# A change to a kernel

A Trainium2 kernel in raw Bass. Each change is traced through the code before it is run; then its result is given, and at the end why.

## The inputs

From the reference program:

~~~python
kernel_name = 'mk_cond_resid_d2_seqx_r4_f5b6bb'
~~~

The reference program's inputs, by name, type and shape:

~~~text
x: float32 [16, 256, 256]
cond_1024: float32 [16, 256]
L0_cond_Wx: float32 [256, 1024]
L0_cond_Wh: float32 [256, 1024]
L0_cond_b: float32 [1024]
L1_cond_base_up: float32 [256, 256]
L1_cond_base_down: float32 [256, 256]
L1_cond_ln_gamma: float32 [256]
L1_cond_ln_beta: float32 [256]
L1_cond_W1: float32 [256, 256]
L1_cond_bias1: float32 [256]
L1_cond_W2: float32 [256, 8192]
L1_cond_bias2: float32 [8192]
~~~

## The kernel

This version passes the check below. Parts that the changes do not touch are left out, as marked.

~~~python
from contextlib import ExitStack
import concourse.bass as bass
from concourse import mybir
F32 = mybir.dt.float32
ALU = mybir.AluOpType
ACT = mybir.ActivationFunctionType
AX = mybir.AxisListType
B, T, D, H = 16, 256, 256, 256
G = 4
P = 128
NQ, NM, C = 4, 2, 32
TB = 8
NBLK = T // TB
RANK = 8
GC = 3 * C
OC = NM * C
ZW = NM * GC + OC
OG = NM
XQ = NQ
XW = G * H // XQ
LN_EPS = 1e-5
QUARTERS = (1, 2, 0, 3)
W_STEPS = 5
EARLY = 3
N_PIECES = 8
PIECES = ((0, 0, 0, 2, 2, 4, 5, 7, 8), (0, 1, 2, 3, 4, 5, 6, 7, 8), (0, 1, 2, 3, 4, 5, 6, 7, 8))
EVACUATE_AT = (1, 3, 5, 7)
N_X = 4
WARM_UP = 4
def lstm_adapter(nc, x, cond, Wx, Wh, b, base_up, base_down, gamma, beta, W1, bias1, W2, bias2, out):
    ctx = ExitStack()
    with ctx:
        def sb(name, shape):
            return ctx.enter_context(nc.sbuf_tensor(name, shape, F32))
        def psum(name):
            return ctx.enter_context(nc.psum_tensor(name, [P, 512], F32))
        def sem(name):
            return ctx.enter_context(nc.semaphore(name))
        ident = sb("ident", [P, P])
        zeros = sb("zeros", [P, P])
        ones = sb("ones", [P, P])
        gelu_0 = sb("gelu_0", [1, 1])
# ... lines 43 to 45 left out
        b_row = sb("b_row", [1, G * H])
        wx = sb("wx", [P, NM, G * H])
        wh = sb("wh", [P, NM, G * H])
        b_all = sb("b_all", [P, G * H])
        down_raw = sb("down_raw", [P, NM, D])
        down = sb("down", [P, NM, D])
        up_raw = sb("up_raw", [P, NM, D])
        up_t = sb("up_t", [P, 2, D])
        a1_t = sb("a1_t", [P, D])
# ... lines 55 to 64 left out
        c_t = sb("c_t", [P, 2, B])
        w1 = sb("w1", [P, 2, D])
        b1_col = sb("b1_col", [P, 2])
        hid_win = sb("hid_win", [P, 2, 3 * B])
        w2_tiles = [sb(f"w2_{n}", [P, 2, D * RANK]) for n in range(3)]
        w2 = {q: w2_tiles[n % 3] for n, q in enumerate(QUARTERS)}
        b2_row = sb("b2_row", [2, 4, D * RANK])
        w_tmp = sb("w_tmp", [P, 2, D])
        x_nat = [sb(f"x_nat{i}", [P, D]) for i in range(2)]
        x_t = [sb(f"x_t{i}", [P, NM, P]) for i in range(N_X)]
        proj = [sb(f"proj{i}", [P, G * H]) for i in range(2)]
        seed = [sb(f"seed{i}", [P, TB, ZW]) for i in range(2)]
        h_first = sb("h_first", [P, NM, B])
        gates = [[sb(f"gates{i}_{m}", [P, 4 * B]) for m in range(NM)] for i in range(2)]
        gate_o = sb("gate_o", [P, NM * B])
        prod = [sb(f"prod{m}", [P, 2 * B]) for m in range(NM)]
        h_t = [sb(f"h_t{i}", [P, NM, TB, 32]) for i in range(2)]
        xp = [sb(f"xp{i}", [P, NM, P]) for i in range(2)]
        xp_early = [sb(f"xp_early{i}", [P, NM, P]) for i in range(EARLY)]
        lanes = range(2)
        u_own = [sb(f"u_own{i}", [P, P]) for i in lanes]
        v_own = [sb(f"v_own{i}", [P, P]) for i in lanes]
        act_t = [sb(f"act_t{i}", [P, 2, P]) for i in lanes]
        y_t = sb("y_t", [P, NM, P])
        y_nat = [[sb(f"y_nat{lane}_{i}", [P, D]) for i in range(2)] for lane in lanes]
        z_bank = [psum(f"z{m}") for m in range(NM)]
        o_bank = psum("z_o")
        aux = psum("aux")
        out_bank = psum("out_bank")
        x_bank = [psum(f"x_bank{i}") for i in range(2)]
        tanc_bank = psum("tanc")
        tanc = [tanc_bank[:, 0:B], o_bank[:, 2 * OC:2 * OC + B]]
        zt = [z_bank[m][:, GC:2 * GC] for m in range(NM)]
        zt_o = o_bank[:, OC:2 * OC]
        mid_bank, up_bank = (aux, x_bank[0]), (out_bank, x_bank[1])
        consts_made = sem("consts_made")
        zeroed = sem("zeroed")
        w_loaded = {n: sem(f"{n}_loaded") for n in
                    ("wx_if", "wx_og", "wh", "b", "down", "up", "ln", "cond", "w1", "b2row")}
        w2_loaded = [sem(f"w2_loaded{q}") for q in range(4)]
        wx_ready, wh_ready = sem("wx_ready"), sem("wh_ready")
# ... lines 106 to 108 left out
        bits_set = sem("bits_set")
        seeds_zeroed = sem("seeds_zeroed")
        h0_psum = sem("h0_psum")
        ln_step, ln_pow = sem("ln_step"), sem("ln_pow")
        cond_t_psum, cond_t_ready = sem("cond_t_psum"), sem("cond_t_ready")
        hidden_psum, hidden_ready = sem("hidden_psum"), sem("hidden_ready")
        up_psum, up_ready = sem("up_psum"), sem("up_ready")
        w_psum, w_copied = sem("w_psum"), sem("w_copied")
        wt_psum, wt_ready = sem("wt_psum"), sem("wt_ready")
        x_loaded = [sem(f"x_loaded{i}") for i in range(2)]
        xt_psum, xt_ready = sem("xt_psum"), sem("xt_ready")
        xz_psum, xz_ready = sem("xz_psum"), sem("xz_ready")
        seed_loaded = [sem(f"seed_loaded{i}") for i in range(2)]
        both = range(NM)
        seeded = [sem(f"seeded{m}") for m in both]
        seeded_o, zo_ready, gate_o_ready = sem("seeded_o"), sem("zo_ready"), sem("gate_o_ready")
        z_ready = [sem(f"z_ready{m}") for m in both]
        gates_ready = [sem(f"gates_ready{m}") for m in both]
        prod_ready = [sem(f"prod_ready{m}") for m in both]
        cell_ready = [sem(f"cell_ready{m}") for m in both]
        tanc_ready = [sem(f"tanc_ready{m}") for m in both]
        turned = [sem(f"turned{m}") for m in both]
        turned_o = sem("turned_o")
        ht_ready = [sem(f"ht_ready{m}") for m in both]
        xp_ready = sem("xp_ready")
        u_psum, u_ready = ([sem(f"{n}{i}") for i in lanes] for n in ("u_psum", "u_ready"))
# ... lines 135 to 140 left out
        def gate_cols(t, gate):
            quadrants = t[:, :].rearrange("p (j n) -> p j n", n=ZW)
            if gate == 2:
                return quadrants[:, :, NM * GC:ZW].rearrange("p j (m c) -> p m j c", c=C)
            place = {0: 0, 1: 1, 3: 2}[gate]
            return quadrants[:, :, 0:NM * GC].rearrange("p j (m g c) -> p g m j c", m=NM, c=C)[:, place]
        class Blk:
            def __init__(self, it, par, shift=0):
                self.k = it * 2 + par + shift
                self.par, self.turn, self.p = self.k % 2, self.k // 2, par
            def plus(self, n):
                return Blk(0, 0, self.k + n)
            def at_least(self, n):
                return self.k >= n
            def exists(self):
                return 0 <= self.k < NBLK
        def schedule(one_block):
            for pair in range(NBLK // 2):
                for par in range(2):
                    one_block(Blk(pair, par), pair < NBLK // 2 - 1)
        class Job:
            def __init__(self, blk, lane):
                self.blk, self.lane = blk, lane
                self.seq = blk.plus(-EARLY) if lane == 0 else blk
                self.xp = xp[blk.par] if lane == 0 else xp_early[blk.k]
        def follower(k):
            return Job(k.plus(-1), 0) if k.at_least(EARLY + 1) else None
        def early(k):
            n = k.k - (NBLK - 2)
            return Job(Blk(0, 0, n), 1) if 0 <= n < EARLY else None
        def deferred(k):
            return k.plus(-1).k < NBLK - 2
        end = Blk(NBLK // 2, 0)
        last, last_early = follower(end), early(end)
        @block.sync
        def _(sp):
            def load_x(f):
                first = f.k * TB
                if f.at_least(2):
                    sp.wait_ge(xt_psum, f.k - 1)
                sp.dma_start(x_nat[f.par][:, :], x[:, first:first + TB, :]).then_inc(x_loaded[f.par], 16)
            def load_seed(f):
                consumed = f.k * TB - TB
                if f.at_least(2):
                    for gone in (*seeded, seeded_o):
                        sp.wait_ge(gone, consumed)
                else:
                    sp.wait_ge(seeds_zeroed, f.k + 1)
                sp.wait_ge(xz_ready, f.k * XQ + XQ)
                for j in range(NQ):
                    sp.dma_start(seed[f.par][32 * j:32 * j + B, :, :], proj[f.par][:, ZW * j:ZW * (j + 1)])\
                      .then_inc(seed_loaded[f.par], 16)
            def store_y(a):
                first = a.blk.k * TB
                sp.wait_ge(y_copied[a.lane], a.seq.k + 1)
                sp.dma_start(out[:, first:first + TB, :], y_nat[a.lane][a.seq.par][:, :])\
                  .then_inc(stored[a.lane][a.seq.par], 16)
            by_half = "(m p) n -> p m n"
            def load_cols(dst, src, lo, src_lo, n, name):
                sp.dma_start(dst[:, :, lo:lo + n], src.rearrange(by_half, m=NM)[:, :, src_lo:src_lo + n])\
                  .then_inc(w_loaded[name], 16)
            w2_q = W2.rearrange("(k p) (q n) -> q p k n", p=P, q=4)
            def load_w2(q):
                sp.dma_start(w2[q][:, :, :], w2_q[q]).then_inc(w2_loaded[q], 16)
            load_x(Blk(0, 0))
            sp.dma_start(b_row[:, :], b.rearrange("(a n) -> a n", a=1)).then_inc(w_loaded["b"], 16)
            load_cols(wx, Wx, 0, 0, 2 * H, "wx_if")
            load_cols(wx, Wx, 2 * H, 2 * H, 2 * H, "wx_og")
            sp.dma_start(c_in[:, :], cond).then_inc(w_loaded["cond"], 16)
            load_cols(wh, Wh, 2 * H, 3 * H, H, "wh")
            load_cols(wh, Wh, 0, 0, 2 * H, "wh")
            load_cols(wh, Wh, 3 * H, 2 * H, H, "wh")
            load_x(Blk(0, 1))
            sp.dma_start(c_gamma[:, :], gamma.partition_broadcast(B)).then_inc(w_loaded["ln"], 16)
            sp.dma_start(c_beta[:, :], beta.partition_broadcast(B)).then_inc(w_loaded["ln"], 16)
            load_seed(Blk(0, 0))
            load_x(Blk(0, 0, 2))
            sp.dma_start(w1[:, :, :], W1.rearrange("(k p) n -> p k n", p=P)).then_inc(w_loaded["w1"], 16)
            sp.dma_start(b1_col[:, :], bias1.rearrange("(k p) -> p k", p=P),
                         allow_slow_non_contiguous=True).then_inc(w_loaded["w1"], 16)
            load_cols(up_raw, base_up, 0, 0, D, "up")
            load_w2(QUARTERS[0])
            load_seed(Blk(0, 1))
            load_cols(down_raw, base_down, 0, 0, D, "down")
            def one_block(k, front):
                if k.plus(3).exists():
                    load_x(k.plus(3))
                if not k.at_least(1):
                    load_w2(QUARTERS[1])
                if front:
                    load_seed(k.plus(2))
                if not k.at_least(1):
                    load_w2(QUARTERS[2])
                if not k.at_least(2) and k.k == 1:
                    sp.wait_ge(w_psum, 1)
                    load_w2(QUARTERS[3])
                done = follower(k.plus(-1))
                if done and done.seq.exists():
                    store_y(done)
                if early(k):
                    store_y(early(k))
            schedule(one_block)
            store_y(follower(Blk(NBLK // 2 - 1, 1)))
            store_y(last_early)
            store_y(last)
            for lane, jobs in enumerate((NBLK - EARLY, EARLY)):
                for i in range(2):
                    sp.wait_ge(stored[lane][i], 16 * ((jobs + 1 - i) // 2))
        @block.scalar
        def _(act):
            act.wait_ge(zeroed, 1)
            act.activation(gelu_0[:, :], zeros[0:1, 0:1], ACT.Gelu)
            def evacuate_x(f):
                act.wait_ge(xt_psum, f.k + 1)
                if f.at_least(N_X):
                    act.wait_ge(xp_ready, (f.k - N_X + 1) * 2)
                act.activation(x_t[f.k % N_X][:, :, :],
                               aux[:, 0:NM * P].rearrange("p (m t) -> p m t", m=NM), ACT.Copy,
                               scale=2.0).then_inc(xt_ready, 1)
            def seed_bank(buf, s, m):
                act.activation(z_bank[m][:, 0:GC], seed[buf][:, s, GC * m:GC * (m + 1)], ACT.Copy)\
                   .then_inc(seeded[m], 1)
            def seed_o(buf, s):
                act.activation(o_bank[:, 0:OC], seed[buf][:, s, NM * GC:ZW], ACT.Copy).then_inc(seeded_o, 1)
            def gelu_mid(a):
                act.wait_ge(mid_psum[a.lane], a.seq.k + 1)
                if a.seq.at_least(1):
                    act.wait_ge(out_psum[a.lane], a.seq.k)
                act.activation(act_t[a.lane][:, :, :],
                               mid_bank[a.lane][:, 0:2 * P].rearrange("p (l t) -> p l t", l=2),
                               ACT.Gelu).then_inc(act_ready[a.lane], 1)
            def copy_y(a):
                act.wait_ge(y_psum[a.lane], a.seq.k + 1)
                if a.seq.at_least(2):
                    act.wait_ge(stored[a.lane][a.seq.par], a.seq.turn * 16)
                act.activation(y_nat[a.lane][a.seq.par][:, :], up_bank[a.lane][:, 0:D], ACT.Copy).then_inc(y_copied[a.lane], 1)
            def make_weights(k, s):
                if k == 0 and s == 3:
                    act.wait_ge(w_loaded["w1"], 32)
                    act.wait_ge(hidden_psum, 1)
                    for i in range(2):
                        act.activation(hid_win[:, i, B:2 * B], aux[:, i * B:(i + 1) * B], ACT.Gelu,
                                       bias=b1_col[:, i:i + 1]).then_inc(hidden_ready, 1)
                if k == 0 and s in (4, 5):
                    act.wait_ge(up_psum, s - 3)
                    act.activation(up_t[:, s - 4, :], out_bank[:, 0:D], ACT.Copy).then_inc(up_ready, 1)
                if 0 <= (k - 1) * TB + s < 4 * W_STEPS and ((k - 1) * TB + s) % W_STEPS == W_STEPS - 1:
                    n = ((k - 1) * TB + s) // W_STEPS
                    q = QUARTERS[n]
                    act.wait_ge(w_psum, n + 1)
                    src = out_bank[:, 0:D]
                    if q == 0:
                        ins = act.activation(a1_t[:, :], src, ACT.Copy)
                    elif q == 1:
                        ins = act.activation(w_tmp[:, 0, :], src, ACT.Copy)
                    elif q == 2:
                        ins = act.activation(w_tmp[:, 1, :], src, ACT.Copy, scale=0.5)
                    else:
                        ins = act.activation(b2_t[:, :], src, ACT.Copy)
                    ins.then_inc(w_copied, 1)
                if k == 2 and s in (2, 6):
                    n = s // 4
                    act.wait_ge(wt_psum, n + 1)
                    act.activation((b1_w, a2_w)[n][:, :, :], aux[:, 0:2 * P].rearrange("p (l t) -> p l t", l=2),
                                   ACT.Copy).then_inc(wt_ready, 1)
            def double_g(t, lo, ready):
                act.activation(t[:, :, lo:lo + H], t[:, :, lo:lo + H], ACT.Copy, scale=2.0).then_inc(ready, 1)
            evacuate_x(Blk(0, 0))
            act.wait_ge(w_loaded["wx_og"], 16)
            double_g(wx, 3 * H, wx_ready)
            evacuate_x(Blk(0, 1))
            act.wait_ge(w_loaded["wh"], 48)
            double_g(wh, 2 * H, wh_ready)
            act.wait_ge(bits_set, 1)
            act.wait_ge(seed_loaded[0], 16 * NQ)
            for m in both:
                seed_bank(0, 0, m)
            seed_o(0, 0)
            def one_block(k, front):
                a, e, done = follower(k), early(k), follower(k.plus(-1))
                for s in range(TB):
                    n = k.k * TB + (s + 1)
                    more = s < TB - 1 or front or k.p == 0
                    ahead, s_next = (k, s + 1) if s < TB - 1 else (k.plus(1), 0)
                    def gates_of(m):
                        act.wait_ge(turned[m], n)
                        act.activation(gates[s % 2][m][:, 0:3 * B].rearrange("p (g b) -> p g b", b=B),
                                       zt[m].rearrange("p (g c) -> p g c", c=C)[:, :, 0:B], ACT.Tanh,
                                       scale=0.25).then_inc(gates_ready[m], 1)
                    def tanh_o():
                        act.wait_ge(turned_o, n)
                        act.activation(gate_o[:, :].rearrange("p (m b) -> p m b", b=B),
                                       zt_o.rearrange("p (m c) -> p m c", c=C)[:, :, 0:B], ACT.Tanh,
                                       scale=0.25).then_inc(gate_o_ready, 1)
                    def tanh_cell(m):
                        act.wait_ge(cell_ready[m], n)
                        act.activation(tanc[m], gates[(s + 1) % 2][m][:, 3 * B:4 * B], ACT.Tanh,
                                       scale=0.5).then_inc(tanc_ready[m], 1)
                    gates_of(0)
                    gates_of(1)
                    tanh_o()
                    tanh_cell(0)
                    if more:
                        act.wait_ge(gates_ready[0], n)
                        seed_bank(ahead.par, s_next, 0)
                    tanh_cell(1)
                    if more:
                        act.wait_ge(gates_ready[1], n)
                        seed_bank(ahead.par, s_next, 1)
                        act.wait_ge(gate_o_ready, n)
                        act.wait_ge(ht_ready[1], n + 1)
                        seed_o(ahead.par, s_next)
                    if s == TB - 2 and (front or k.p == 0):
                        ahead = k.plus(1)
                        act.wait_ge(seed_loaded[ahead.par], (ahead.turn + 1) * (16 * NQ))
                    if s == 0 and not k.at_least(1):
                        evacuate_x(k.plus(2))
                    if not k.at_least(EARLY + 1):
                        make_weights(k.k, s)
                    if s == 2 and e:
                        gelu_mid(e)
                    if s == 3 and a:
                        gelu_mid(a)
                    if s == (4 if deferred(k) else 0) and done and done.seq.exists():
                        copy_y(done)
                    if s == 7 and e:
                        copy_y(e)
                    if s == (6 if a else 7) and k.plus(3).exists():
                        evacuate_x(k.plus(3))
            schedule(one_block)
            copy_y(follower(Blk(NBLK // 2 - 1, 1)))
            gelu_mid(last_early)
            gelu_mid(last)
# ... lines 374 to 376 left out
        def _(pe):
            def transpose_x(f, halves):
                if 0 in halves:
                    pe.wait_ge(x_loaded[f.par], (f.turn + 1) * 16)
                for m in halves:
                    ins = pe.transpose(aux[:, m * P:(m + 1) * P], x_nat[f.par][:, m * P:(m + 1) * P], ident[:, :])
                if 1 in halves:
                    ins.then_inc(xt_psum, 1)
            def project(f, pieces):
                for i in pieces:
                    q, kc = i // 2, i % 2
                    if i == 0:
                        pe.wait_ge(xt_ready, f.k + 1)
                    if kc == 0 and not f.at_least(1):
                        if q == 0:
                            pe.wait_ge(w_loaded["wx_if"], 16)
                        if q == 1:
                            pe.wait_ge(b_ready, 3)
                        if q == 2:
                            pe.wait_ge(w_loaded["wx_og"], 16)
                        if q == 3:
                            pe.wait_ge(wx_ready, 1)
                    if kc == 0 and (f.at_least(1) or q >= 2):
                        pe.wait_ge(xz_ready, f.k * XQ + (q - 1))
                    ins = pe.matmul(x_bank[q % 2][:, 0:XW], x_t[f.k % N_X][:, kc, :], wx[:, kc, q * XW:(q + 1) * XW],
                                    start=(kc == 0), stop=(kc == 1))
                    if kc == 1:
                        ins.then_inc(xz_psum, 1)
            def down_rank(a):
                if a.lane == 0 and a.seq.at_least(1):
                    pe.wait_ge(v_ready[0], a.seq.k)
                pe.wait_ge(wt_ready, 2)
                pe.wait_ge(xp_ready, a.blk.k * 2 + 2)
                for m in both:
                    ins = pe.matmul(mid_bank[a.lane][:, 0:P], a2_w[:, m, :], a.xp[:, m, :],
                                    start=(m == 0), stop=(m == 1))
                ins.then_inc(u_psum[a.lane], 1)
            def down_full(a, parts):
                for i in parts:
# ... lines 416 to 420 left out
                    cols = slice(l * P, (l + 1) * P)
                    lhs, rhs = ((down[:, part, cols], a.xp[:, part, :]) if part < 2 else
                                (b2_t[:, cols], u_own[a.lane][:, :]))
                    ins = pe.matmul(mid_bank[a.lane][:, cols], lhs, rhs, start=(part == 0), stop=(part == 2))
                    if i == 5:
                        ins.then_inc(mid_psum[a.lane], 1)
            def up_rank(a):
                pe.wait_ge(act_ready[a.lane], a.seq.k + 1)
                for l in range(2):
                    ins = pe.matmul(mid_bank[a.lane][:, 0:P], b1_w[:, l, :], act_t[a.lane][:, l, :],
                                    start=(l == 0), stop=(l == 1))
                ins.then_inc(v_psum[a.lane], 1)
# ... lines 433 to 468 left out
            def transpose_y(a, halves):
                if 0 in halves:
                    pe.wait_ge(y_ready[a.lane], a.seq.k + 1)
                for m in halves:
                    ins = pe.transpose(up_bank[a.lane][:, m * P:(m + 1) * P], y_t[:, m, :], ident[:, :])
                if 1 in halves:
                    ins.then_inc(y_psum[a.lane], 1)
            def make_weights(k, s):
# ... lines 477 to 482 left out
                if k == 0 and s == 3:
                    pe.wait_ge(w_loaded["w1"], 32)
                    pe.wait_ge(cond_t_ready, 1)
                    for i in range(2):
# ... lines 487 to 490 left out
                if k == 0 and s in (4, 5):
                    if s == 4:
                        pe.wait_ge(w_loaded["up"], 16)
                    else:
                        pe.wait_ge(up_ready, 1)
# ... lines 496 to 499 left out
                if 0 <= (k - 1) * TB + s < 4 * W_STEPS:
                    n, i = divmod((k - 1) * TB + s, W_STEPS)
                    q = QUARTERS[n]
                    if n == 0 and i == 0:
                        pe.wait_ge(w_loaded["b2row"], 32)
                        pe.wait_ge(window_made, 1)
                        pe.wait_ge(hidden_ready, 2)
# ... lines 507 to 537 left out
            transpose_x(Blk(0, 0), both)
            pe.wait_ge(w_loaded["b"], 16)
            for i, bank in enumerate((out_bank, x_bank[1])):
                pe.matmul(bank[:, :], ones[0:1, :], b_row[0:1, i * 2 * H:(i + 1) * 2 * H],
                          start=True, stop=True).then_inc(b_psum, 1)
            project(Blk(0, 0), range(N_PIECES))
            pe.wait_ge(w_loaded["cond"], 16)
            for m in both:
                ins = pe.transpose(out_bank[:, m * B:(m + 1) * B], c_in[:, m * P:(m + 1) * P], ident[0:B, 0:B])
# ... lines 547 to 550 left out
            def one_block(k, front):
# ... lines 552 to 554 left out
                for s in range(TB):
# ... lines 556 to 563 left out
                    for i, (kc, m) in enumerate(order):
                        if kc not in [other[0] for other in order[:i]]:
                            pe.wait_ge(ht_ready[kc], n)
                        if kc == 0:
                            pe.wait_ge(seeded_o if m == OG else seeded[m], n)
                        gates_of = wh[:, kc, :].rearrange("p (g u) -> p g u", g=G)
                        for j in range(NQ):
                            rows = slice(32 * j, 32 * j + B)
                            if m == OG:
                                dst = o_bank[rows, 0:OC].rearrange("p (m c) -> p m c", m=NM)
                                rhs = gates_of[:, G - 1, :].rearrange("p (m u) -> p m u", m=NM)[:, :, C * j:C * (j + 1)]
                            else:
                                unit = m * P + C * j
                                dst = z_bank[m][rows, 0:GC].rearrange("p (g c) -> p g c", c=C)
                                rhs = gates_of[:, 0:G - 1, unit:unit + C]
                            ins = pe.matmul(dst, h_prev[:, kc, :], rhs, start=False, stop=(kc == 1),
                                            skip_group_check=True)
                        if kc == 1:
                            ins.then_inc(zo_ready if m == OG else z_ready[m], 1)
                    if done and done.seq.exists():
                        if deferred(k) and s in (3, 4):
                            transpose_y(done, (s - 3,))
                    if s == 7 and not front and k.p == 1:
                        pe.wait_ge(v_ready[1], last_early.seq.k)
                        down_rank(last_early)
                    if s in x_steps and k.plus(3).exists():
                        if not k.at_least(1):
                            pe.wait_ge(hidden_ready, 2)
                        if k.at_least(EARLY - 1) and not k.at_least(EARLY):
                            pe.wait_ge(wt_ready, 2)
                        if a and s == x_steps[0]:
                            pe.wait_ge(v_ready[0], a.seq.k + 1)
                        transpose_x(k.plus(3), [m for m in both if x_steps[m] == s])
                    if a:
# ... lines 598 to 605 left out
                        if front and s in (5, 6, 7):
                            up_full(a, range(2 * s - 10, 2 * s - 8))
                        if not front and s >= 5:
                            up_rows(a, (("l0",), ("l1",), ("v", "x0", "x1"))[s - 5], whole=(s == 7))
                    if e:
                        if s == 0:
                            pe.wait_ge(xz_ready, NBLK * XQ)
                            down_rank(e)
                        if s in (1, 2):
# ... lines 615 to 619 left out
                    if front:
                        if not k.at_least(1):
                            if s == 0:
                                transpose_x(f, both)
                            if s < 2:
                                project(Blk(0, 1), range(4 + 2 * s, 6 + 2 * s))
                        project(f, range(pieces[s], pieces[s + 1]))
                    if not k.at_least(EARLY + 1):
                        make_weights(k.k, s)
            schedule(one_block)
            down_full(last_early, range(6))
            down_rank(last)
            up_rank(last_early)
            down_full(last, range(6))
            up_rows(last_early, ("l0", "x0", "x1"))
            up_rank(last)
            up_rows(last_early, ("l1", "v"), whole=True)
            up_rows(last, ("l0", "x0", "x1", "l1", "v"), whole=True)
        @block.vector
        def _(dve):
            def evacuate_projection(f, q):
                dve.wait_ge(xz_psum, f.k * XQ + (q + 1))
                if q == 0 and f.at_least(2):
                    dve.wait_ge(seed_loaded[f.par], f.turn * (16 * NQ))
                units = "p (m j c) -> p m j c"
                dve.tensor_tensor(gate_cols(proj[f.par], q), x_bank[q % 2][:, 0:XW].rearrange(units, m=NM, c=C),
                                  b_all[:, q * XW:(q + 1) * XW].rearrange(units, m=NM, c=C), ALU.add)\
                   .then_inc(xz_ready, 1)
            def mask(bank, dst, done):
                dve.tensor_tensor(dst[:, :].rearrange("p (b t) -> p b t", b=B),
                                  bank[:, 0:P].rearrange("p (b t) -> p b t", b=B),
                                  own_row[:, :].unsqueeze(2).to_broadcast([P, B, TB]), ALU.mult).then_inc(done, 1)
            def mask_u(a):
                dve.wait_ge(u_psum[a.lane], a.seq.k + 1)
                mask(mid_bank[a.lane], u_own[a.lane], u_ready[a.lane])
            def mask_v(a):
                dve.wait_ge(v_psum[a.lane], a.seq.k + 1)
                mask(mid_bank[a.lane], v_own[a.lane], v_ready[a.lane])
            def add_residual(a):
                dve.wait_ge(out_psum[a.lane], a.seq.k + 1)
                dve.tensor_tensor(y_t[:, :, :], a.xp[:, :, :],
                                  up_bank[a.lane][:, 0:NM * P].rearrange("p (m t) -> p m t", m=NM), ALU.add)\
                   .then_inc(y_ready[a.lane], 1)
# ... lines 663 to 671 left out
            dve.wait_ge(b_ready, 3)
            for q in range(XQ):
                evacuate_projection(Blk(0, 0), q)
            dve.wait_ge(h0_psum, 1)
            for m in both:
                dve.tensor_scalar(h_first[:, m, :], out_bank[:, m * B:(m + 1) * B], 2.0, None, ALU.mult)\
                   .then_inc(ht_ready[m], 1)
            dve.wait_ge(w_loaded["cond"], 16)
            dve.reduce_sum(c_stat[:, 0:1], c_in[:, :], AX.X).then_inc(ln_step, 1)
            dve.wait_ge(ln_step, 1)
# ... lines 682 to 690 left out
            for q in range(2):
                evacuate_projection(Blk(0, 1), q)
            dve.wait_ge(consts_made, 2)
            dve.tensor_copy(one_win[:, :].rearrange("p (r b) -> p r b", b=B),
                            ident[0:2, 0:2].unsqueeze(2).to_broadcast([2, 2, B])).then_inc(window_made, 1)
            dve.reduce_sum(own_row[:, :], ident[:, :].rearrange("p (r b) -> p b r", b=B), AX.X).then_inc(zeroed, 1)
            def turn(m, n):
                dve.wait_ge(z_ready[m], n)
                dve.transpose(zt[m], z_bank[m][:, 0:GC]).then_inc(turned[m], 1)
            def turn_o(n):
                dve.wait_ge(zo_ready, n)
                dve.transpose(zt_o, o_bank[:, 0:OC]).then_inc(turned_o, 1)
            def cell_products(s, m, n):
                now = gates[s % 2][m]
                dve.wait_ge(gates_ready[m], n)
                dve.scalar_tensor_tensor(prod[m][:, :], now[:, 0:2 * B], 1.0, now[:, 2 * B:4 * B],
                                         ALU.add, ALU.mult).then_inc(prod_ready[m], 1)
            def new_cell(s, m, n):
                dve.wait_ge(prod_ready[m], n)
                dve.scalar_tensor_tensor(gates[(s + 1) % 2][m][:, 3 * B:4 * B], prod[m][:, B:2 * B], 0.5,
                                         prod[m][:, 0:B], ALU.mult, ALU.add).then_inc(cell_ready[m], 1)
            def new_hidden(k, s, m, n):
                if m == 0:
                    dve.wait_ge(gate_o_ready, n)
                dve.wait_ge(tanc_ready[m], n)
                dve.scalar_tensor_tensor(h_t[k.par][:, m, s, 0:B], gate_o[:, B * m:B * (m + 1)], 1.0, tanc[m],
                                         ALU.add, ALU.mult).then_inc(ht_ready[m], 1)
            def make_weights(k, s):
                if k == 0 and s == 0:
                    dve.wait_ge(ln_pow, 1)
                    dve.wait_ge(w_loaded["ln"], 32)
                    dve.scalar_tensor_tensor(c_sq[:, :], c_mid[:, :], c_stat[:, 4:5], c_gamma[:, :],
                                             ALU.mult, ALU.mult).then_inc(ln_pow, 1)
# ... lines 724 to 730 left out
                if k == 1 and s == 0:
                    dve.wait_ge(w_loaded["down"], 16)
                    dve.tensor_scalar(down[:, :, :], down_raw[:, :, :], 0.5, None, ALU.mult).then_inc(down_ready, 1)
            def one_block(k, front):
                a, e, f, done = follower(k), early(k), k.plus(2), follower(k.plus(-1))
                for s in range(TB):
                    n = k.k * TB + (s + 1)
                    if s == 0 and k.at_least(2):
                        dve.wait_ge(xp_ready, k.k * 2 - 2)
                    turn(0, n)
                    turn(1, n)
                    cell_products(s, 0, n)
                    turn_o(n)
                    new_cell(s, 0, n)
                    cell_products(s, 1, n)
                    new_cell(s, 1, n)
                    new_hidden(k, s, 0, n)
                    new_hidden(k, s, 1, n)
                    if s == 0 and a:
                        mask_u(a)
                    if s == 0 and e:
                        mask_u(e)
                    if s == 3 and e:
                        mask_v(e)
                    if s == 4 and a:
                        mask_v(a)
                    if s == 2 and deferred(k) and done and done.seq.exists():
                        add_residual(done)
                    if not k.at_least(1) and s < 2:
                        evacuate_projection(Blk(0, 1), 2 + s)
                    if front and k.at_least(1) and s in EVACUATE_AT:
                        evacuate_projection(f, EVACUATE_AT.index(s))
                    if not k.at_least(1) and s in (2, 5, 6, 7):
                        evacuate_projection(f, max(0, s - 4))
                    if not k.at_least(EARLY + 1):
                        make_weights(k.k, s)
            schedule(one_block)
# ... lines 768 to 772 left out
        def _(pool):
            pool.memset(ident[:, :], 0.0).then_inc(consts_made, 1)
            pool.wait_ge(consts_made, 1)
            pool.affine_select(out=ident[:, :], in_=ident[:, :], compare_op=ALU.not_equal, fill=1.0, base=0,
                               pattern=[[-1, P]], channel_multiplier=1).then_inc(consts_made, 1)
            pool.memset(neg_half[:, :], -0.5).then_inc(consts_made, 1)
            pool.memset(ones[:, :], 1.0).then_inc(consts_made, 1)
            def add_h(k):
                pool.wait_ge(xt_ready, k.k + 1)
                dst = xp[k.par] if k.at_least(EARLY) else xp_early[k.k]
                if k.at_least(EARLY + 2):
                    pool.wait_ge(y_psum[0], k.k - EARLY - 1)
                for m in both:
                    pool.wait_ge(ht_ready[m], k.k * TB + (TB + 1))
                    tokens = "p (b t) -> p b t"
                    pool.tensor_tensor(dst[:, m, :].rearrange(tokens, b=B),
                                       x_t[k.k % N_X][:, m, :].rearrange(tokens, b=B),
                                       h_t[k.par][:, m, :, 0:B].rearrange("p t b -> p b t"), ALU.add)\
                        .then_inc(xp_ready, 1)
            wide = D * RANK * 4
            b2_flat = b2_row[:, :, :].rearrange("p q n -> p (q n)")
            pool.dma_start(b2_flat[0:1, :], bias2.rearrange("(a n) -> a n", a=1)).then_inc(w_loaded["b2row"], 16)
            pool.dma_start(b2_flat[1:2, 0:wide - 1], bias2[1:wide].rearrange("(a n) -> a n", a=1))\
                .then_inc(w_loaded["b2row"], 16)
            for i in range(2):
                pool.memset(seed[i][:, :, :], 0.0).then_inc(seeds_zeroed, 1)
            pool.wait_ge(ln_step, 6)
            pool.tensor_tensor(c_stat[:, 4:5], c_stat[:, 3:4], neg_half[:, :], ALU.pow).then_inc(ln_pow, 1)
            def one_block(k, front):
                add_h(k)
            schedule(one_block)
_INS = ["x", "cond_1024", "L0_cond_Wx", "L0_cond_Wh", "L0_cond_b", "L1_cond_base_up", "L1_cond_base_down",
        "L1_cond_ln_gamma", "L1_cond_ln_beta", "L1_cond_W1", "L1_cond_bias1", "L1_cond_W2", "L1_cond_bias2"]
def kernel(**inputs):
    import numpy as _np
    import concourse.bacc as _bacc
    from concourse import mybir as _mybir
    from concourse.bass_utils import run_bass_kernel_spmd as _run
    nc = _bacc.Bacc("TRN2", target_bir_lowering=False, num_devices=1)
    arrays, args = {}, []
    for name in _INS:
        a = _np.ascontiguousarray(inputs[name])
        arrays[f"in_{name}"] = a
        args.append(nc.dram_tensor(f"in_{name}", a.shape, _mybir.dt.from_np(a.dtype), kind="ExternalInput").ap())
    args.append(nc.dram_tensor("out_0", (B, T, D), F32, kind="ExternalOutput").ap())
    lstm_adapter(nc, *args)
    r = _run(nc, [arrays], core_ids=[0])
    return r.results[0]["out_0"]
~~~

## The check

Each version is built for the chip and then run in the instruction-level simulator with its race detector on. The run must end, and the outputs must be finite and agree with the reference within bounds. A version can fail by a data race, a semaphore race, a deadlock, NaN or inf, wrong values, a read of memory that it has not written, or a refusal by the build. The simulator fills memory that was never written with NaN and refuses most reads of bytes that still belong to an earlier tile.

## Change 1, to the kernel above

~~~diff
--- before.py
+++ after.py
@@ -27,6 +27,7 @@
 EVACUATE_AT = (1, 3, 5, 7)
 N_X = 4
 WARM_UP = 4
+FIRST = 2
 def lstm_adapter(nc, x, cond, Wx, Wh, b, base_up, base_down, gamma, beta, W1, bias1, W2, bias2, out):
     ctx = ExitStack()
     with ctx:
@@ -74,6 +75,7 @@
         x_t = [sb(f"x_t{i}", [P, NM, P]) for i in range(N_X)]
         proj = [sb(f"proj{i}", [P, G * H]) for i in range(2)]
         seed = [sb(f"seed{i}", [P, TB, ZW]) for i in range(2)]
+        first_seed = sb("first_seed", [P, FIRST, ZW])
         h_first = sb("h_first", [P, NM, B])
         gates = [[sb(f"gates{i}_{m}", [P, 4 * B]) for m in range(NM)] for i in range(2)]
         gate_o = sb("gate_o", [P, NM * B])
@@ -119,6 +121,7 @@
         xt_psum, xt_ready = sem("xt_psum"), sem("xt_ready")
         xz_psum, xz_ready = sem("xz_psum"), sem("xz_ready")
         seed_loaded = [sem(f"seed_loaded{i}") for i in range(2)]
+        first_loaded = [sem(f"first_loaded{t}") for t in range(FIRST)]
         both = range(NM)
         seeded = [sem(f"seeded{m}") for m in both]
         seeded_o, zo_ready, gate_o_ready = sem("seeded_o"), sem("zo_ready"), sem("gate_o_ready")
@@ -172,6 +175,17 @@
             return k.plus(-1).k < NBLK - 2
         end = Blk(NBLK // 2, 0)
         last, last_early = follower(end), early(end)
+        def load_first_seeds(engine, quadrants):
+            engine.wait_ge(seeds_zeroed, 1)
+            engine.wait_ge(xz_ready, XQ)
+            for t in range(FIRST):
+                for j in quadrants:
+                    engine.dma_start(first_seed[32 * j:32 * j + B, t, :], proj[0][t:P:TB, ZW * j:ZW * (j + 1)])\
+                          .then_inc(first_loaded[t], 16)
+        by_half = "(m p) n -> p m n"
+        def load_cols(engine, dst, src, lo, src_lo, n, name):
+            engine.dma_start(dst[:, :, lo:lo + n], src.rearrange(by_half, m=NM)[:, :, src_lo:src_lo + n])\
+                  .then_inc(w_loaded[name], 16)
         @block.sync
         def _(sp):
             def load_x(f):
@@ -179,15 +193,15 @@
                 if f.at_least(2):
                     sp.wait_ge(xt_psum, f.k - 1)
                 sp.dma_start(x_nat[f.par][:, :], x[:, first:first + TB, :]).then_inc(x_loaded[f.par], 16)
-            def load_seed(f):
+            def load_seed(f, quadrants=range(NQ)):
                 consumed = f.k * TB - TB
                 if f.at_least(2):
                     for gone in (*seeded, seeded_o):
                         sp.wait_ge(gone, consumed)
                 else:
-                    sp.wait_ge(seeds_zeroed, f.k + 1)
+                    sp.wait_ge(seeds_zeroed, f.k + 2)
                 sp.wait_ge(xz_ready, f.k * XQ + XQ)
-                for j in range(NQ):
+                for j in quadrants:
                     sp.dma_start(seed[f.par][32 * j:32 * j + B, :, :], proj[f.par][:, ZW * j:ZW * (j + 1)])\
                       .then_inc(seed_loaded[f.par], 16)
             def store_y(a):
@@ -195,33 +209,30 @@
                 sp.wait_ge(y_copied[a.lane], a.seq.k + 1)
                 sp.dma_start(out[:, first:first + TB, :], y_nat[a.lane][a.seq.par][:, :])\
                   .then_inc(stored[a.lane][a.seq.par], 16)
-            by_half = "(m p) n -> p m n"
-            def load_cols(dst, src, lo, src_lo, n, name):
-                sp.dma_start(dst[:, :, lo:lo + n], src.rearrange(by_half, m=NM)[:, :, src_lo:src_lo + n])\
-                  .then_inc(w_loaded[name], 16)
             w2_q = W2.rearrange("(k p) (q n) -> q p k n", p=P, q=4)
             def load_w2(q):
                 sp.dma_start(w2[q][:, :, :], w2_q[q]).then_inc(w2_loaded[q], 16)
             load_x(Blk(0, 0))
             sp.dma_start(b_row[:, :], b.rearrange("(a n) -> a n", a=1)).then_inc(w_loaded["b"], 16)
-            load_cols(wx, Wx, 0, 0, 2 * H, "wx_if")
-            load_cols(wx, Wx, 2 * H, 2 * H, 2 * H, "wx_og")
+            load_cols(sp, wx, Wx, 0, 0, 2 * H, "wx_if")
+            load_cols(sp, wx, Wx, 2 * H, 2 * H, 2 * H, "wx_og")
             sp.dma_start(c_in[:, :], cond).then_inc(w_loaded["cond"], 16)
-            load_cols(wh, Wh, 2 * H, 3 * H, H, "wh")
-            load_cols(wh, Wh, 0, 0, 2 * H, "wh")
-            load_cols(wh, Wh, 3 * H, 2 * H, H, "wh")
+            load_cols(sp, wh, Wh, 2 * H, 3 * H, H, "wh")
+            load_cols(sp, wh, Wh, 0, 0, 2 * H, "wh")
+            load_cols(sp, wh, Wh, 3 * H, 2 * H, H, "wh")
             load_x(Blk(0, 1))
             sp.dma_start(c_gamma[:, :], gamma.partition_broadcast(B)).then_inc(w_loaded["ln"], 16)
             sp.dma_start(c_beta[:, :], beta.partition_broadcast(B)).then_inc(w_loaded["ln"], 16)
-            load_seed(Blk(0, 0))
             load_x(Blk(0, 0, 2))
+            load_first_seeds(sp, (0, 1))
+            load_seed(Blk(0, 0), (0, 1))
             sp.dma_start(w1[:, :, :], W1.rearrange("(k p) n -> p k n", p=P)).then_inc(w_loaded["w1"], 16)
             sp.dma_start(b1_col[:, :], bias1.rearrange("(k p) -> p k", p=P),
                          allow_slow_non_contiguous=True).then_inc(w_loaded["w1"], 16)
-            load_cols(up_raw, base_up, 0, 0, D, "up")
+            load_cols(sp, up_raw, base_up, 0, 0, D, "up")
             load_w2(QUARTERS[0])
             load_seed(Blk(0, 1))
-            load_cols(down_raw, base_down, 0, 0, D, "down")
+            load_cols(sp, down_raw, base_down, 0, 0, D, "down")
             def one_block(k, front):
                 if k.plus(3).exists():
                     load_x(k.plus(3))
@@ -257,11 +268,11 @@
                 act.activation(x_t[f.k % N_X][:, :, :],
                                aux[:, 0:NM * P].rearrange("p (m t) -> p m t", m=NM), ACT.Copy,
                                scale=2.0).then_inc(xt_ready, 1)
-            def seed_bank(buf, s, m):
-                act.activation(z_bank[m][:, 0:GC], seed[buf][:, s, GC * m:GC * (m + 1)], ACT.Copy)\
+            def seed_bank(src, s, m):
+                act.activation(z_bank[m][:, 0:GC], src[:, s, GC * m:GC * (m + 1)], ACT.Copy)\
                    .then_inc(seeded[m], 1)
-            def seed_o(buf, s):
-                act.activation(o_bank[:, 0:OC], seed[buf][:, s, NM * GC:ZW], ACT.Copy).then_inc(seeded_o, 1)
+            def seed_o(src, s):
+                act.activation(o_bank[:, 0:OC], src[:, s, NM * GC:ZW], ACT.Copy).then_inc(seeded_o, 1)
             def gelu_mid(a):
                 act.wait_ge(mid_psum[a.lane], a.seq.k + 1)
                 if a.seq.at_least(1):
@@ -308,20 +319,23 @@
             evacuate_x(Blk(0, 0))
             act.wait_ge(w_loaded["wx_og"], 16)
             double_g(wx, 3 * H, wx_ready)
-            evacuate_x(Blk(0, 1))
             act.wait_ge(w_loaded["wh"], 48)
             double_g(wh, 2 * H, wh_ready)
+            evacuate_x(Blk(0, 1))
+            load_first_seeds(act, (2, 3))
             act.wait_ge(bits_set, 1)
-            act.wait_ge(seed_loaded[0], 16 * NQ)
+            act.wait_ge(first_loaded[0], 16 * NQ)
             for m in both:
-                seed_bank(0, 0, m)
-            seed_o(0, 0)
+                seed_bank(first_seed, 0, m)
+            seed_o(first_seed, 0)
+            act.wait_ge(first_loaded[1], 16 * NQ)
             def one_block(k, front):
                 a, e, done = follower(k), early(k), follower(k.plus(-1))
                 for s in range(TB):
                     n = k.k * TB + (s + 1)
                     more = s < TB - 1 or front or k.p == 0
                     ahead, s_next = (k, s + 1) if s < TB - 1 else (k.plus(1), 0)
+                    source = seed[ahead.par] if ahead.at_least(1) or s_next >= FIRST else first_seed
                     def gates_of(m):
                         act.wait_ge(turned[m], n)
                         act.activation(gates[s % 2][m][:, 0:3 * B].rearrange("p (g b) -> p g b", b=B),
@@ -340,16 +354,18 @@
                     gates_of(1)
                     tanh_o()
                     tanh_cell(0)
+                    if not k.at_least(1) and s_next == FIRST:
+                        act.wait_ge(seed_loaded[0], 16 * NQ)
                     if more:
                         act.wait_ge(gates_ready[0], n)
-                        seed_bank(ahead.par, s_next, 0)
+                        seed_bank(source, s_next, 0)
                     tanh_cell(1)
                     if more:
                         act.wait_ge(gates_ready[1], n)
-                        seed_bank(ahead.par, s_next, 1)
+                        seed_bank(source, s_next, 1)
                         act.wait_ge(gate_o_ready, n)
                         act.wait_ge(ht_ready[1], n + 1)
-                        seed_o(ahead.par, s_next)
+                        seed_o(source, s_next)
                     if s == TB - 2 and (front or k.p == 0):
                         ahead = k.plus(1)
                         act.wait_ge(seed_loaded[ahead.par], (ahead.turn + 1) * (16 * NQ))
@@ -794,8 +810,13 @@
             pool.dma_start(b2_flat[0:1, :], bias2.rearrange("(a n) -> a n", a=1)).then_inc(w_loaded["b2row"], 16)
             pool.dma_start(b2_flat[1:2, 0:wide - 1], bias2[1:wide].rearrange("(a n) -> a n", a=1))\
                 .then_inc(w_loaded["b2row"], 16)
+            pool.memset(first_seed[:, :, :], 0.0).then_inc(seeds_zeroed, 1)
             for i in range(2):
                 pool.memset(seed[i][:, :, :], 0.0).then_inc(seeds_zeroed, 1)
+            pool.wait_ge(xz_ready, XQ)
+            for j in (2, 3):
+                pool.dma_start(seed[0][32 * j:32 * j + B, :, :], proj[0][:, ZW * j:ZW * (j + 1)])\
+                    .then_inc(seed_loaded[0], 16)
             pool.wait_ge(ln_step, 6)
             pool.tensor_tensor(c_stat[:, 4:5], c_stat[:, 3:4], neg_half[:, :], ALU.pow).then_inc(ln_pow, 1)
             def one_block(k, front):
~~~

### Trace

**1. The hunks.**
- `FIRST = 2` and `first_seed`: new SBUF buffer [128, 2, 256] F32, 2 KiB per partition.
- `first_loaded[0..1]`: two new semaphores.
- `load_first_seeds(engine, quadrants)`: waits `seeds_zeroed` 1 and `xz_ready` 4. It issues DMAs from strided rows of `proj[0]` into `first_seed`.
- `load_cols` gains an engine argument and moves out of the sync block.
- `load_seed` gains `quadrants`, and its wait becomes `f.k + 2`.
- Sync preamble: `load_x` of block 2 moves ahead of the first seeds. SP takes quadrants 0 and 1 of both `first_seed` and `seed[0]`.
- Scalar: `seed_bank`/`seed_o` take a source buffer, `evacuate_x(Blk(0, 1))` moves after `double_g(wh...)`, ACT issues quadrants 2 and 3 of `first_seed`, and the waits move.
- Scalar loop: `source` is selected, with a new wait on `seed_loaded[0]` when block 0 has `s_next == 2`.
- Pool: a memset of `first_seed` precedes those of `seed[0]` and `seed[1]`. Two Pool DMAs then write quadrants 2 and 3 of `seed[0]`.

**2. Shapes and rows of `first_seed`.** ZW = 2·96 + 64 = 256. A projection row is b·8 + t, since the load is `x[:, first:first + TB, :]`. For t = 0, `proj[0][0:128:8, ...]` gives rows 0, 8, ..., 120, which is 16 rows; for t = 1 it gives 1, 9, ..., 121. The destination is 16 partitions from 32j and 256 columns at slot t. Both sides have 16·256 elements. The partition step of 8 sits in dim 0, and the DMA page takes the partition from dim 0. The compute engines' one-row rule is not involved. Quadrant j reads columns 256j onward, as `load_seed` does. The values are right.

**3. Who writes the unused rows of `first_seed`?** Each activation reads all 128 partitions, while the DMAs fill 16 rows in each 32. The memset fills the rest and raises `seeds_zeroed` to 1. Both SP and ACT wait for 1 before their DMAs, so the memset precedes every write into `first_seed` and every ACT read.

**4. `first_loaded` counts.** For each t, SP issues j = 0, 1 and ACT issues j = 2, 3: 4·16 = 64. The waits are `16 * NQ` = 64, the full total, so no partial mixture can meet them. ACT waits for slot 0 before the first seed and for slot 1 before the loop.

**5. Is the seed selection right?** Block 0, s = 0: `s_next` = 1, source `first_seed`. At s = 1, `s_next` = 2: `act.wait_ge(seed_loaded[0], 16 * NQ)` comes before `seed_bank`, with source `seed[0]`. At s = 7, ahead is block 1, slot 0, source `seed[1]`; the wait at s = 6 covers it. A middle block such as 5 has `ahead.at_least(1)`, hence `seed[1]`, or `seed[0]` at its last step. The last block, 31, has `more` false at s = 7. This matches the old indices.

**6. `seed_loaded[0]` counts with two issuers.** Block 0 gives 32 from SP and 32 from Pool. Could block 2's DMAs supply part of the 64? They wait for `seeded` ≥ 8, and ACT reaches the third seed only after its wait for 64. Block 0's count is therefore complete before block 2's increments begin. The later target for block 2 is (1 + 1)·64 = 128, also exact.

**7. Could block 2's evacuation overwrite `proj[0]` under the `first_seed` DMAs?** DVE at k = 0, s = 2 waits `seed_loaded[0]` ≥ 64, which says nothing of `first_loaded`. However, DVE has already waited for `gates_ready` in step 0. ACT issues those gates after both `first_loaded` waits, so these reads have ended. The chain closes it.

**8. Deadlock through the moved instructions?** ACT's `load_first_seeds` needs `xz_ready` 4. That needs PE's block 0 projections, whose `wx_ready` and `xt_ready` come earlier on ACT. `evacuate_x(Blk(0, 1))` is still before this new wait; the x load of block 1 follows the wh loads on SP and does not depend on the new waits. `load_x` of block 2 waits `xt_psum` ≥ 1, met by the first transpose. Pool's `xz_ready` wait precedes `ln_step`, whose printed start in DVE comes after those four evacuations. The left-out preamble lines of PE and DVE are not judged. No printed line forms a cycle.

**9. `seeds_zeroed` thresholds.** Values are 1 for `first_seed`, 2 for `seed[0]`, 3 for `seed[1]`. SP's `load_seed` waits 2 for block 0 and 3 for block 1. Those thresholds are correct, but they guard only SP.

**10. What orders Pool's own DMAs after its memset of `seed[0]`?** Pool runs:
`pool.memset(seed[i][:, :, :], 0.0).then_inc(seeds_zeroed, 1)`
`pool.wait_ge(xz_ready, XQ)`
`pool.dma_start(seed[0][32 * j:32 * j + B, :, :], ...)` for j = 2, 3.
The memset writes all 128 partitions, including 64–79 and 96–111, which the DMAs write too. This is a write after write on 16 KiB·8 per quadrant's row set, slots 0 to 7. Pool never waits on `seeds_zeroed`.

**11. Correction to the size in step 10.** One row of `seed[0]` is 8·256·4 = 8 KiB, so each DMA overlaps 16 rows of 8 KiB. The overlap itself stands.

**12. Does program order on Pool close it?** The Trainium skill's PSUM page separates dispatch from completion: the sequencer waits only for earlier instructions to be dispatched, and an increment attached to the instruction signals completion. Its GPSIMD page adds that consecutive Pool instructions are no barrier between cores. The SDMA engines then write by themselves. The kernel itself writes `pool.wait_ge(consts_made, 1)` between the `ident` memset and its next Pool use. Program order does not close it.

**13. Does `xz_ready` ≥ 4 close it transitively?** Its printed producers are DVE evacuations, waiting on `xz_psum`, `b_ready` and their operands. PE's project waits on `xt_ready`, the weights, `wx_ready` and `b_ready`. None of these printed waits names `seeds_zeroed`. SP's and ACT's waits on it come after they have already supplied what block 0's projection needs. The memset is usually long over in time, but no semaphore carries that fact to the DMA. Some DVE and PE setup lines are left out, so an unseen wait there cannot be excluded.

**14. Remaining places.** PSUM destinations are unchanged. The 2 KiB of extra space cannot be summed with the left-out allocations. The moved `load_cols` calls carry the same slices and semaphores.

**15. Weighing.** Shapes, counts, source selection and reuse of `proj[0]` close. The one open pair is Pool's memset of `seed[0]` and Pool's DMAs into quadrants 2 and 3 of it, with only an unrelated wait between them. The values would probably come out right in simulated time, but the race detector should find two unordered writes. A data race is the forecast; the doubt is whether the detector orders a Pool DMA after earlier Pool work.

Verdict before the run: it fails with a data race (chance of passing: 24 in 100).

### Result

The version failed with a data race.

~~~text
RaceCondition: Single-core race (core 0)
WRITE(seed0) without proper synchronization with prior op WRITE(seed0) which is Pool instruction #13, but this WRITE is only synchronized with Pool instructions through #9. The current op is SDMA packets on SWDGE queue 0 (qPoolDynamic) engines 0,1,2,3,4,5,6,7,8,9,10,11,12,13,14,15 (#2 on engine 0).
Prior Instruction I-19590 :  PL Memset out=[dt.float32@seed0_set:[[2048, 128], [1, 2048]]] mode=Const constant=0  update:S[seeds_zeroed]++1
Current Instruction I-19593 :  PL DMACopy wait:S[xz_ready]>=4 out=[dt.float32@seed0_set+131072:[[2048, 16], [256, 8], [1, 256]]] in=[dt.float32@proj0_set+512:[[1024, 128], [1, 1], [1, 256]]] queue=qPoolDynamic mode=Copy oob_is_err=True cce_op=AluOpType.bypass single_packet=False ant_dge_precooked=False  update:S[seed_loaded0]+=16
~~~

## Trying a fix

Step 10 found this fault: the prior op I-19590 is Pool's memset of `seed[0]` (#13), and the current I-19593 is Pool's DMA carrying only `xz_ready`>=4, synchronized through Pool #9. Pool itself must wait on `seeds_zeroed`; 3 counts every memset already issued.

~~~diff
--- before.py
+++ after.py
@@ -814,4 +814,5 @@
             for i in range(2):
                 pool.memset(seed[i][:, :, :], 0.0).then_inc(seeds_zeroed, 1)
+            pool.wait_ge(seeds_zeroed, 3)
             pool.wait_ge(xz_ready, XQ)
             for j in (2, 3):
~~~

The wait comes after all three memsets, whose increments total exactly 3, so it is satisfiable and orders both Pool DMAs after the memset of `seed[0]`. No later increment of `seeds_zeroed` exists to race with it. Remaining doubts are a fault the first one hid: `seed_loaded[0]` raised from both the SP and the Pool queue, or left-out preamble lines around the moved `evacuate_x`. The printed chains close, so a pass is likely. Chance of passing: 85 in 100.

The patched version stopped with an error in the simulator.

~~~text
RuntimeError: Attempt to update semaphore #143 seed_loaded0 but it's being used by a software dma
~~~

### A second try, on top of the first

The first fault is gone and one it hid now shows: the message names semaphore #143, `seed_loaded0`, and no longer the memset. Change 1 gave it two kinds of issuer. `load_seed` raises it by 32 for block 0 from SP, a hardware DGE queue, and the new `.then_inc(seed_loaded[0], 16)` raises it twice from Pool, a software one. The simulator refuses an update from another kind of issuer once a software DMA uses the semaphore. Trace step 6 added the counts only. A repair has to give Pool's two DMAs their own semaphore, waited at 32, and subtract 32 from every wait on `seed_loaded[0]`: 32, 96, 160 and on. This keeps Pool's share of the loading. `b2row` has only Pool as issuer and `first_loaded` only SP and ACT, so neither mixes the kinds.

~~~diff
--- before.py
+++ after.py
@@ -122,4 +122,5 @@
         xz_psum, xz_ready = sem("xz_psum"), sem("xz_ready")
         seed_loaded = [sem(f"seed_loaded{i}") for i in range(2)]
+        seed_soft = sem("seed_soft")
         first_loaded = [sem(f"first_loaded{t}") for t in range(FIRST)]
         both = range(NM)
@@ -176,4 +177,8 @@
         end = Blk(NBLK // 2, 0)
         last, last_early = follower(end), early(end)
+        def wait_seed(engine, par, turns):
+            engine.wait_ge(seed_loaded[par], turns * (16 * NQ) - (32 if par == 0 else 0))
+            if par == 0 and turns == 1:
+                engine.wait_ge(seed_soft, 32)
         def load_first_seeds(engine, quadrants):
             engine.wait_ge(seeds_zeroed, 1)
@@ -356,5 +361,5 @@
                     tanh_cell(0)
                     if not k.at_least(1) and s_next == FIRST:
-                        act.wait_ge(seed_loaded[0], 16 * NQ)
+                        wait_seed(act, 0, 1)
                     if more:
                         act.wait_ge(gates_ready[0], n)
@@ -369,5 +374,5 @@
                     if s == TB - 2 and (front or k.p == 0):
                         ahead = k.plus(1)
-                        act.wait_ge(seed_loaded[ahead.par], (ahead.turn + 1) * (16 * NQ))
+                        wait_seed(act, ahead.par, ahead.turn + 1)
                     if s == 0 and not k.at_least(1):
                         evacuate_x(k.plus(2))
@@ -657,5 +662,5 @@
                 dve.wait_ge(xz_psum, f.k * XQ + (q + 1))
                 if q == 0 and f.at_least(2):
-                    dve.wait_ge(seed_loaded[f.par], f.turn * (16 * NQ))
+                    wait_seed(dve, f.par, f.turn)
                 units = "p (m j c) -> p m j c"
                 dve.tensor_tensor(gate_cols(proj[f.par], q), x_bank[q % 2][:, 0:XW].rearrange(units, m=NM, c=C),
@@ -818,5 +823,5 @@
             for j in (2, 3):
                 pool.dma_start(seed[0][32 * j:32 * j + B, :, :], proj[0][:, ZW * j:ZW * (j + 1)])\
-                    .then_inc(seed_loaded[0], 16)
+                    .then_inc(seed_soft, 16)
             pool.wait_ge(ln_step, 6)
             pool.tensor_tensor(c_stat[:, 4:5], c_stat[:, 3:4], neg_half[:, :], ALU.pow).then_inc(ln_pow, 1)
~~~

Each semaphore now has one kind of issuer. Block 0 gives 32 on `seed_loaded[0]` and 32 on `seed_soft`; block 2 brings the former to 96, which `wait_seed(act, 0, 2)` asks. ACT and DVE both wait for the Pool half before `seed[0]` is read or `proj[0]` overwritten, and block 2's increments follow those waits. The risks are an unseen wait on `seed_loaded` in a left-out line, one more semaphore, and `first_loaded` being raised by SP and ACT together. Chance of passing: 85 in 100.

The patched version passed the check.

The pass confirms both repairs together, without a chip run. The patch cures the race and keeps Pool's share. Threshold 3 adds `seed[1]`'s memset, where 2 would do; it does not count "every memset already issued", since `ident`, `neg_half` and `ones` raise `consts_made`. DVE's `seed_soft` wait repeats order that ACT's wait already gives. Step 6 did not add "the counts only": it also ordered block 2's increments. The second try's "has to" is too strict: a semaphore of their own is one repair, and issuing Pool's two DMAs from SP or ACT would also keep `seed_loaded[0]` to one kind of issuer.

## Why change 1 failed

By the Trainium skill's GPSIMD page, completion gates what waits on the instruction's semaphore and does not hold back the next Pool instruction. Before the change SP issued all four quadrants after `sp.wait_ge(seeds_zeroed, f.k + 1)`. Whether a chip is exposed too was not run; the memset probably ends well before `xz_ready` reaches 4.

The second fault is a rule of the simulator: a semaphore that a software DMA uses takes no update from another kind of issuer. Before the change SP alone raised it.

The trace in hindsight. The forecast was right. Steps 10, 12 and 13 decided it. Step 10's "16 KiB·8 per quadrant's row set" is right: 16 rows of 1 KiB in each of 8 slots are 128 KiB. Step 11 calls itself a correction but gives the same total, as 16 rows of 8 KiB. Step 13 rested partly on left-out DVE and PE lines; the message settles that no wait there orders memset #13. The doubt in step 15, whether the detector orders a Pool DMA after earlier Pool work, is settled: it does not here. Step 6's count of 32 plus 32 is sound arithmetically, but the first try's run shows that the simulator refuses the shared semaphore, so step 15's "The one open pair" missed a second fault. The patched version keeps the two kinds of issuer apart.

To carry over. When a DMA into a memset buffer moves to the engine that issued the memset, check that it still waits for the memset's completion, on the memset's semaphore or on one whose increment is ordered after it, or that it follows an explicit drain of that engine. Pool's program order does not give that order, and a wait on the source data gives it only if the producers of that data were themselves ordered after the memset. Where the move is from SP to Pool, check also that the DMA's own completion semaphore is not shared with SP's DMAs.
